# A change to a kernel

A Trainium2 kernel in Tile for eight cores. Each change is traced through the code before it is run; then its result is given, and at the end why.

## The inputs

From the reference program:

~~~python
kernel_name = 'mk_adj_resnorm_d2_adj_r2_9b1f3f'
~~~

The reference program's inputs, by name, type and shape, before any split over the cores:

~~~text
x: bfloat16 [8, 1024, 256]
adj: bfloat16 [1024, 1024]
L0_gnn_W: bfloat16 [256, 256]
L0_gnn_a: bfloat16 [512, 1]
L0_gnn_beta: bfloat16 [1]
L1_gnn_w3_w: bfloat16 [256, 512]
L1_gnn_w3_b: bfloat16 [256]
L1_gnn_u3_w: bfloat16 [256, 256]
L1_gnn_u3_b: bfloat16 [256]
L1_gnn_w4_w: bfloat16 [256, 512]
L1_gnn_w4_b: bfloat16 [256]
L1_gnn_w5_w: bfloat16 [256, 512]
L1_gnn_w5_b: bfloat16 [256]
L1_gnn_u5_w: bfloat16 [256, 256]
L1_gnn_u5_b: bfloat16 [256]
~~~

## The kernel

This version passes the check below.

~~~python
import concourse.bass as bass
import concourse.tile as tile
from concourse import mybir
from concourse.masks import make_identity
F32 = mybir.dt.float32
BF = mybir.dt.bfloat16
HF = mybir.dt.float16
AF = mybir.ActivationFunctionType
OP = mybir.AluOpType
ET = mybir.EngineType
P = 128
N = 1024
D = 256
T = 8
H = 512
EPS = 1e-5
LAST_CHUNKS = [(0, 512), (512, 256), (768, 256)]
def input_shard_spec():
    return {"x": (("core_a", "core_b", "hbm"), None, None)}
def kernel(tc, ins, outs):
    nc = tc.nc
    x = ins["x"][0]
    adj = ins["adj"]
    out = outs[0]
    groups = [list(range(8))]
    with (
        tc.sbuf_pool(name="const", bufs=1) as cst,
        tc.sbuf_pool(name="state", bufs=1) as st,
        tc.sbuf_pool(name="work", bufs=2) as wk,
        tc.sbuf_pool(name="att", bufs=3) as at,
        tc.sbuf_pool(name="small", bufs=6) as sm,
    ):
        x_nat = cst.tile([P, T, D], BF, name="x_nat")
        xr = x.rearrange("(t p) d -> p t d", p=P)
        wext = cst.tile([P, 2, D + 1], BF, name="wext")
        arow = cst.tile([P, 512], BF, name="arow")
        nc.sync.dma_start(out=x_nat[:, 0:4], in_=xr[:, 0:4])
        nc.scalar.dma_start(out=wext[:, :, 0:D], in_=ins["L0_gnn_W"].rearrange("(k p) f -> p k f", p=P))
        nc.scalar.dma_start(out=arow[:], in_=ins["L0_gnn_a"].rearrange("f o -> o f").broadcast_to([P, 512]))
        nc.sync.dma_start(out=x_nat[:, 4:8], in_=xr[:, 4:8])
        adj_nat = [cst.tile([P, N], BF, name=f"adj{t}") for t in range(T)]
        nc.sync.dma_start(out=adj_nat[0][:], in_=adj[0:P, :])
        pid = nc.sync.partition_id()
        adj_own = cst.tile([P, N], BF, name="adj_own")
        nc.sync.dma_start(out=adj_own[:], in_=adj[bass.ds(pid * P, P), :])
        for t in range(1, T):
            nc.sync.dma_start(out=adj_nat[t][:], in_=adj[t * P:(t + 1) * P, :])
        beta = cst.tile([P, 1], BF, name="beta")
        nc.gpsimd.dma_start(out=beta[:], in_=ins["L0_gnn_beta"].rearrange("(o f) -> o f", o=1).broadcast_to([P, 1]))
        braw = cst.tile([P, 5, 2], BF, name="braw")
        for k, nm in enumerate(("L1_gnn_w3_b", "L1_gnn_u3_b", "L1_gnn_w4_b", "L1_gnn_w5_b", "L1_gnn_u5_b")):
            nc.gpsimd.dma_start(out=braw[:, k, :], in_=ins[nm].rearrange("(o p) -> p o", p=P))
        wraw = {}
        for nm, w in (("L1_gnn_w4_w", 512), ("L1_gnn_u3_w", 256), ("L1_gnn_w5_w", 512), ("L1_gnn_u5_w", 256), ("L1_gnn_w3_w", 512)):
            wraw[nm] = cst.tile([P, 2, w], BF, name="raw_" + nm)
            nc.sync.dma_start(out=wraw[nm][:], in_=ins[nm].rearrange("(o p) i -> p o i", p=P))
        ident = cst.tile([P, P], BF, name="ident")
        make_identity(nc, ident[:])
        nident = cst.tile([P, P], BF, name="nident")
        nc.vector.tensor_scalar(nident[:], ident[:], -1.0, None, OP.mult)
        warm = cst.tile([P, H], BF, name="warm")
        nc.vector.memset(warm[:], 0.0)
        nhalf = cst.tile([P, 4], F32, name="nhalf")
        nc.vector.memset(nhalf[:], -0.5)
        betaf = cst.tile([P, 1], F32, name="betaf")
        bias_r = cst.tile([P, 2], F32, name="bias_r")
        bias_z = cst.tile([P, 2], F32, name="bias_z")
        bias_h = cst.tile([P, 2], F32, name="bias_h")
        adjT_own = cst.tile([P, T, P], BF, name="adjT_own")
        adjT = cst.tile([P, T, T, P], BF, name="adjT")
        wT = {k: cst.tile([P, 2, D], BF, name="wT_" + k) for k in ("w4", "u3", "d3", "w5", "u5")}
        xT = cst.tile([P, 2, N], BF, name="xT")
        hext = cst.tile([P, T, D], BF, name="hext")
        s1 = cst.tile([P, T], F32, name="s1")
        s1_02 = cst.tile([P, T], F32, name="s1_02")
        s2b08 = cst.tile([P, N], HF, name="s2b08")
        s2b02 = cst.tile([P, N], HF, name="s2b02")
        hN = [st.tile([P, T, D], BF, name=f"hN{s}") for s in range(3)]
        hT = [st.tile([P, 2, N], BF, name=f"hT{s}") for s in range(3)]
        every = [st.tile([P, 8, w // P, D], BF, name=f"every{i}") for i, (_, w) in enumerate(LAST_CHUNKS)]
        with tc.psum_pool(name="psb", bufs=2) as psB, tc.psum_pool(name="psa", bufs=1) as psA, tc.manual_schedule(engines={ET.PE}):
            wp = psB.tile([P, H], F32, tag="hp", name="wp")
            for q in range(6):
                nc.tensor.matmul(wp[:], warm[:, 0:P], warm[:], start=True, stop=True)
            wa = cst.tile([P, 2, 2], F32, name="wa")
            wa2b = cst.tile([P, 2, P], BF, name="wa2b")
            for a in (1, 0):
                for k in range(2):
                    scr = wk.tile([P, D], F32, name="scr")
                    nc.vector.tensor_tensor_reduce(scr[:], wext[:, k, 0:D], arow[:, a * D:(a + 1) * D], 1.0, 0.0, OP.mult, OP.add, wa[:, k, a:a + 1])
                    if a:
                        nc.vector.tensor_copy(wa2b[:, k, :], wa[:, k, 1:2].broadcast_to([P, P]))
                    else:
                        nc.vector.tensor_copy(wext[:, k, D:D + 1], wa[:, k, 0:1])
            for c in range(2):
                px = psB.tile([P, 2, H], BF, tag="tr", name="px")
                for k in range(2):
                    for q in range(4):
                        nc.tensor.transpose(px[:, k, q * P:(q + 1) * P], x_nat[:, 4 * c + q, k * P:(k + 1) * P], ident[:])
                if c == 0:
                    nc.vector.tensor_copy(xT[:, :, 0:H], px[:])
                else:
                    nc.scalar.copy(xT[:, :, H:N], px[:])
            for c in range(2):
                cs = slice(c * H, (c + 1) * H)
                p2 = psB.tile([P, H], F32, tag="hp", name="p2")
                for k in range(2):
                    nc.tensor.matmul(p2[:], wa2b[:, k, :], xT[:, k, cs], start=k == 0, stop=k == 1)
                nc.vector.tensor_scalar(s2b08[:, cs], p2[:], 0.8, None, OP.mult)
                nc.scalar.mul(s2b02[:, cs], p2[:], 0.2)
            def x_times_w(t):
                ph = psA.tile([P, D + 1], F32, tag=f"acc{t % 2}{t // 2 % 2}", name="ph")
                for k in range(2):
                    nc.tensor.matmul(ph[:], xT[:, k, t * P:(t + 1) * P], wext[:, k, :], start=k == 0, stop=k == 1)
                nc.vector.tensor_copy(s1[:, t:t + 1], ph[:, D:D + 1])
                nc.vector.tensor_scalar(s1_02[:, t:t + 1], ph[:, D:D + 1], 0.2, None, OP.mult)
                nc.scalar.copy(hext[:, t, :], ph[:, 0:D])
            for t in range(T):
                x_times_w(t)
            def own_adjacency():
                pt = psB.tile([P, T, P], BF, tag="tr", name="pt")
                for mt in range(T):
                    nc.tensor.transpose(pt[:, mt, :], adj_own[:, mt * P:(mt + 1) * P], ident[:])
                nc.scalar.copy(adjT_own[:], pt[:])
                with tc.collective(replica_groups=groups, shared_outs=[adjT[:]], sems=1) as cc:
                    (rs,) = cc.sems
                    inc = cc.remote_dma_broadcast_einops(adjT[:], adjT_own[:], remote_sem=rs, repeat="R p t n -> S p R t n")
                    cc.wait_inc(rs, inc, acquire=[adjT[:]])
            own_adjacency()
            nc.gpsimd.tensor_copy(betaf[:], beta[:])
            nc.gpsimd.tensor_tensor(bias_z[:], braw[:, 0, :], braw[:, 1, :], OP.add)
            nc.gpsimd.tensor_tensor(bias_r[:], braw[:, 2, :], braw[:, 1, :], OP.add)
            nc.gpsimd.tensor_tensor(bias_h[:], braw[:, 3, :], braw[:, 4, :], OP.add)
            spec = {
                "w4": [("L1_gnn_w4_w", 0, 1), ("L1_gnn_w4_w", 1, 1)],
                "u3": [("L1_gnn_u3_w", 0, 1)],
                "w5": [("L1_gnn_w5_w", 0, 1), ("L1_gnn_w5_w", 1, 1)],
                "u5": [("L1_gnn_u5_w", 0, 1)],
                "d3": [("L1_gnn_w3_w", 0, 1), ("L1_gnn_w3_w", 1, 1), ("L1_gnn_w4_w", 0, -1), ("L1_gnn_w4_w", 1, -1)],
            }
            def weights(key, slot):
                pw = psA.tile([P, 2, D], F32, tag=slot, name="pw")
                terms = spec[key]
                for ik in range(2):
                    for o in range(2):
                        for q, (nm, half, sg) in enumerate(terms):
                            nc.tensor.matmul(pw[:, ik, o * P:(o + 1) * P], wraw[nm][:, o, half * D + ik * P:half * D + (ik + 1) * P],
                                             ident[:] if sg > 0 else nident[:], start=q == 0, stop=q == len(terms) - 1)
                nc.scalar.copy(wT[key][:], pw[:])
            pes, peTs, dens, dgs = {}, {}, {}, {}
            def scores(t):
                lk = at.tile([P, N], HF, name="lk")
                nc.vector.tensor_scalar(lk[:], s2b08[:], s1[:, t:t + 1], s1_02[:, t:t + 1], OP.add, OP.max)
                nc.vector.tensor_tensor(lk[:], lk[:], s2b02[:], OP.add)
                e = at.tile([P, N], F32, name="e", bufs=2)
                mx = sm.tile([P, 1], F32, name="mx")
                nc.vector.tensor_tensor_reduce(e[:], lk[:], adj_nat[t][:], 1.0, -3.0e38, OP.mult, OP.max, mx[:])
                nmx = sm.tile([P, 1], F32, name="nmx")
                nc.gpsimd.tensor_scalar(nmx[:], mx[:], -1.0, None, OP.mult)
                pe = at.tile([P, N], BF, name="pe")
                den = sm.tile([P, 1], F32, name="den")
                nc.scalar.activation(pe[:], e[:], AF.Exp, bias=nmx[:], accum_out=den[:])
                rden = sm.tile([P, 1], F32, name="rden")
                nc.vector.reciprocal(rden[:], den[:])
                dg = at.tile([P, P], BF, name="dg")
                nc.vector.tensor_scalar(dg[:], ident[:], den[:], betaf[:], OP.mult, OP.mult)
                pes[t], dens[t], dgs[t] = pe, rden, dg
            def turn(t):
                ptr = psB.tile([P, T, P], BF, tag="tr", name="ptr")
                for j in range(T):
                    nc.tensor.transpose(ptr[:, j, :], pes[t][:, j * P:(j + 1) * P], ident[:])
                peT = at.tile([P, T, P], BF, name="peT")
                nc.scalar.copy(peT[:], ptr[:])
                peTs[t] = peT
            def attend(t):
                hp = psB.tile([P, D], F32, tag="hp", name="hp")
                nc.tensor.matmul(hp[:], dgs[t][:], hext[:, t, :], start=True, stop=False)
                for j in range(T):
                    nc.tensor.matmul(hp[:], peTs[t][:, j, :], hext[:, j, :], start=False, stop=j == T - 1)
                ex = at.tile([P, D], F32, name="ex")
                nc.scalar.activation(ex[:], hp[:], AF.Exp, scale=dens[t][:])
                rx = at.tile([P, D], F32, name="rx")
                nc.scalar.activation(rx[:], hp[:], AF.Relu, scale=dens[t][:])
                y = at.tile([P, D], F32, name="y")
                nc.vector.scalar_tensor_tensor(y[:], ex[:], 1.0, rx[:], OP.min, OP.add)
                nc.gpsimd.tensor_tensor(y[:], y[:], x_nat[:, t, :], OP.add)
                ag = sm.tile([P, 1, 2], F32, name="ag")
                rs = rstd(nc, sm, [y[:]], ag, nhalf)
                nb = sm.tile([P, 1], F32, name="nb")
                nc.vector.scalar_tensor_tensor(nb[:], ag[:, 0, 0:1], -1.0, rs[:, 0:1], OP.mult, OP.mult)
                nc.scalar.activation(hN[0][:, t, :], y[:], AF.Identity, bias=nb[:], scale=rs[:, 0:1])
            acc = []
            def first_adj(t):
                if not acc:
                    acc.extend([[psA.tile([P, H], F32, tag=f"acc{k}{c}", name=f"acc{k}{c}") for c in range(2)] for k in range(2)])
                phT = psB.tile([P, 2, P], BF, tag="tr", name="phT")
                for k in range(2):
                    nc.tensor.transpose(phT[:, k, :], hN[0][:, t, k * P:(k + 1) * P], ident[:])
                nc.vector.tensor_copy(hT[0][:, :, t * P:(t + 1) * P], phT[:])
                for k in range(2):
                    for c in range(2):
                        adj_mm(nc, acc, hN[0], adjT, t, k, c)
            for t in range(T + 3):
                if t < T:
                    scores(t)
                    turn(t)
                if t == 1:
                    for q, key in enumerate(("w4", "u3", "w5", "u5")):
                        weights(key, f"acc{q % 2}{q // 2}")
                if t == 2:
                    weights("d3", "acc00")
                if 1 <= t <= T:
                    attend(t - 1)
                if t >= 3:
                    first_adj(t - 3)
            aT = [[wk.tile([P, H], BF, tag=f"aT{k}{c}", name=f"aT{k}{c}") for c in range(2)] for k in range(2)]
            for c in range(2):
                evac(nc, aT, acc, c)
            for s in range(3):
                last = s == 2
                chunks = LAST_CHUNKS if last else [(0, H), (H, H)]
                pend = []
                for ci, (n0, w) in enumerate(chunks):
                    gates(tc, nc, psB, wk, sm, s, ci, n0, w, wT, hT, aT, bias_r, bias_z, bias_h, last, pend,
                          lambda i, hn: turn_back(tc, nc, psA, wk, sm, s, i, chunks[i], hn, hN, ident, nhalf, last, every, out, groups))
                if not last:
                    acc = [[psA.tile([P, H], F32, tag=f"acc{k}{c}", name=f"acc{k}{c}") for c in range(2)] for k in range(2)]
                    for t in range(4):
                        for k in range(2):
                            for c in range(2):
                                adj_mm(nc, acc, hN[s + 1], adjT, t, k, c)
                    while pend:
                        pend.pop(0)(psB, "tr")
                    aT = [[wk.tile([P, H], BF, tag=f"aT{k}{c}", name=f"aT{k}{c}") for c in range(2)] for k in range(2)]
                    for c in range(2):
                        for t in range(4, 8):
                            for k in range(2):
                                adj_mm(nc, acc, hN[s + 1], adjT, t, k, c)
                        evac(nc, aT, acc, c)
                else:
                    while pend:
                        pend.pop(0)(psB, "tr")
def gates(tc, nc, psB, wk, sm, s, ci, n0, w, wT, hT, aT, bias_r, bias_z, bias_h, last, pend, finish):
    ns = slice(n0, n0 + w)
    c, q0 = n0 // H, n0 % H
    qs = slice(q0, q0 + w)
    h = hT[s]
    r = wk.tile([P, 2, w], BF, tag="r", name="r")
    z = wk.tile([P, 2, w], BF, tag="z", name="z")
    rh = wk.tile([P, 2, w], BF, tag="rh", name="rh")
    hv = wk.tile([P, 2, w], BF, tag="hv", name="hv")
    zh = wk.tile([P, 2, w], BF, tag="zh", name="zh")
    if last:
        hb = wk.tile([P, 2, w], BF, tag="hb", name="hb")
        nc.gpsimd.tensor_tensor(hb[:], h[:, :, ns], hT[0][:, :, ns], OP.add)
        hn = wk.tile([P, 2, w], BF, tag="hn", name="hn")
        hn_ap, base = hn, hb
    else:
        hn_ap, base = hT[s + 1][:, :, ns], h[:, :, ns]
    pr = [psB.tile([P, w], F32, tag=("tr", "hp")[f], name=f"pr{f}") for f in range(2)]
    fs = [slice(f * P, (f + 1) * P) for f in range(2)]
    for f in range(2):
        for k in range(2):
            nc.tensor.matmul(pr[f][:], wT["u3"][:, k, fs[f]], h[:, k, ns], start=k == 0, stop=False)
    for f in range(2):
        for k in range(2):
            nc.tensor.matmul(pr[f][:], wT["w4"][:, k, fs[f]], aT[k][c][:, qs], start=False, stop=k == 1)
        nc.scalar.activation(r[:, f, :], pr[f][:], AF.Sigmoid, bias=bias_r[:, f:f + 1])
        nc.vector.tensor_tensor(rh[:, f, :], r[:, f, :], h[:, f, ns], OP.mult)
    ph = [psB.tile([P, w], F32, tag=("tr", "hp")[f], name=f"ph{f}") for f in range(2)]
    for f in range(2):
        for k in range(2):
            nc.tensor.matmul(ph[f][:], wT["w5"][:, k, fs[f]], aT[k][c][:, qs], start=k == 0, stop=False)
    for f in range(2):
        for k in range(2):
            nc.tensor.matmul(pr[f][:], wT["d3"][:, k, fs[f]], aT[k][c][:, qs], start=False, stop=k == 1, skip_group_check=True)
        nc.scalar.activation(z[:, f, :], pr[f][:], AF.Sigmoid, bias=bias_z[:, f:f + 1])
        nc.vector.tensor_tensor(zh[:, f, :], z[:, f, :], h[:, f, ns], OP.mult)
        nc.vector.tensor_tensor(zh[:, f, :], base[:, f, :], zh[:, f, :], OP.subtract)
    while pend:
        pend.pop(0)(None, None)
    for f in range(2):
        for k in range(2):
            nc.tensor.matmul(ph[f][:], wT["u5"][:, k, fs[f]], rh[:, k, :], start=False, stop=k == 1)
        nc.scalar.activation(hv[:, f, :], ph[f][:], AF.Tanh, bias=bias_h[:, f:f + 1])
        nc.vector.tensor_tensor(hv[:, f, :], z[:, f, :], hv[:, f, :], OP.mult)
        nc.vector.tensor_tensor(hn_ap[:, f, :], hv[:, f, :], zh[:, f, :], OP.add)
    pend.append(lambda pool, tag: finish(ci, hn_ap)(pool, tag))
def turn_back(tc, nc, psA, wk, sm, s, ci, chunk, hn, hN, ident, nhalf, last, every, out, groups):
    n0, w = chunk
    nt = w // P
    def run(pool, tag):
        pool, tag = (psA, f"acc1{ci % 2}") if pool is None else (pool, tag)
        pn = pool.tile([P, nt, D], BF, tag=tag, name="pn")
        for k in range(2):
            for q in range(nt):
                nc.tensor.transpose(pn[:, q, k * P:(k + 1) * P], hn[:, k, q * P:(q + 1) * P], ident[:])
        if not last:
            nc.vector.tensor_copy(hN[s + 1][:, n0 // P:n0 // P + nt, :], pn[:])
            return
        og = wk.tile([P, nt, D], BF, tag="og", name="og")
        ag = sm.tile([P, nt, 2], F32, tag="agl", name="agl")
        rs = rstd(nc, sm, [pn[:, q, :] for q in range(nt)], ag, nhalf)
        for q in range(nt):
            nc.vector.tensor_scalar(og[:, q, :], pn[:, q, :], ag[:, q, 0:1], rs[:, q:q + 1], OP.subtract, OP.mult)
        ev = every[ci]
        with tc.collective(replica_groups=groups, shared_outs=[ev[:]], sems=1) as cc:
            (sem,) = cc.sems
            inc = cc.remote_dma_broadcast_einops(ev[:], og[:], remote_sem=sem, repeat="R p t d -> S p R t d")
            cc.wait_inc(sem, inc, acquire=[ev[:]])
        for b in range(8):
            (nc.sync if b % 2 else nc.scalar).dma_start(
                out=out[b, n0:n0 + w, :].rearrange("(t p) d -> p t d", p=P), in_=ev[:, b])
    return run
def adj_mm(nc, acc, hn, adjT, t, k, c):
    nc.tensor.matmul(acc[k][c][:], hn[:, t, k * P:(k + 1) * P], adjT[:, 4 * c:4 * c + 4, t, :], start=t == 0, stop=t == T - 1)
def evac(nc, aT, acc, c):
    nc.scalar.copy(aT[0][c][:], acc[0][c][:])
    nc.vector.tensor_copy(aT[1][c][:], acc[1][c][:])
def rstd(nc, sm, srcs, ag, nhalf):
    n = len(srcs)
    bn = sm.tile([P, n, 6], F32, tag=f"bn{n}", name="bn")
    for q, src in enumerate(srcs):
        nc.vector.bn_stats(bn[:, q, :], src)
        nc.vector.bn_aggr(ag[:, q, :], bn[:, q, :])
    ve = sm.tile([P, n], F32, tag=f"ve{n}", name="ve")
    nc.gpsimd.tensor_scalar(ve[:], ag[:, :, 1], EPS, None, OP.add)
    rs = sm.tile([P, n], F32, tag=f"rs{n}", name="rs")
    nc.gpsimd.tensor_tensor(rs[:], ve[:], nhalf[:, 0:n], OP.pow)
    return rs
~~~

## The check

Each version is built for the chip and then run in the instruction-level simulator with its race detector on. The run must end, and the outputs must be finite and agree with the reference within bounds. A version can fail by a data race, a semaphore race, a deadlock, NaN or inf, wrong values, a read of memory that it has not written, or a refusal by the build. The simulator fills memory that was never written with NaN and refuses most reads of bytes that still belong to an earlier tile. Tile gives a tile its slot at its first write; tiles of one tag take their slots in the order in which the code first writes them, while other ready work may be reordered; a deadlock over slots is found when the kernel is built.

## Change 1, to the kernel above

~~~diff
--- before.py
+++ after.py
@@ -1,6 +1,9 @@
+from contextlib import ExitStack
 import concourse.bass as bass
 import concourse.tile as tile
 from concourse import mybir
+from concourse.kernels.custom_comms.operand import get_peer_info
+from concourse.libnrt import ArmIdentity
 from concourse.masks import make_identity
 F32 = mybir.dt.float32
 BF = mybir.dt.bfloat16
@@ -77,8 +80,8 @@
         s2b02 = cst.tile([P, N], HF, name="s2b02")
         hN = [st.tile([P, T, D], BF, name=f"hN{s}") for s in range(3)]
         hT = [st.tile([P, 2, N], BF, name=f"hT{s}") for s in range(3)]
-        every = [st.tile([P, 8, w // P, D], BF, name=f"every{i}") for i, (_, w) in enumerate(LAST_CHUNKS)]
-        with tc.psum_pool(name="psb", bufs=2) as psB, tc.psum_pool(name="psa", bufs=1) as psA, tc.manual_schedule(engines={ET.PE}):
+        every = [st.tile([P, 7, w // P, D], BF, name=f"every{i}") for i, (_, w) in enumerate(LAST_CHUNKS)]
+        with tc.psum_pool(name="psb", bufs=2) as psB, tc.psum_pool(name="psa", bufs=1) as psA, tc.manual_schedule(engines={ET.PE}), ExitStack() as stack:
             wp = psB.tile([P, H], F32, tag="hp", name="wp")
             for q in range(6):
                 nc.tensor.matmul(wp[:], warm[:, 0:P], warm[:], start=True, stop=True)
@@ -218,11 +221,14 @@
                 evac(nc, aT, acc, c)
             for s in range(3):
                 last = s == 2
+                cc = None
+                if last:
+                    cc = stack.enter_context(tc.collective(replica_groups=groups, shared_outs=[e[:] for e in every], sems=len(LAST_CHUNKS)))
                 chunks = LAST_CHUNKS if last else [(0, H), (H, H)]
                 pend = []
                 for ci, (n0, w) in enumerate(chunks):
                     gates(tc, nc, psB, wk, sm, s, ci, n0, w, wT, hT, aT, bias_r, bias_z, bias_h, last, pend,
-                          lambda i, hn: turn_back(tc, nc, psA, wk, sm, s, i, chunks[i], hn, hN, ident, nhalf, last, every, out, groups))
+                          lambda i, hn: turn_back(tc, nc, psA, wk, sm, s, i, chunks[i], hn, hN, ident, nhalf, last, every, out, cc))
                 if not last:
                     acc = [[psA.tile([P, H], F32, tag=f"acc{k}{c}", name=f"acc{k}{c}") for c in range(2)] for k in range(2)]
                     for t in range(4):
@@ -286,7 +292,7 @@
         nc.vector.tensor_tensor(hv[:, f, :], z[:, f, :], hv[:, f, :], OP.mult)
         nc.vector.tensor_tensor(hn_ap[:, f, :], hv[:, f, :], zh[:, f, :], OP.add)
     pend.append(lambda pool, tag: finish(ci, hn_ap)(pool, tag))
-def turn_back(tc, nc, psA, wk, sm, s, ci, chunk, hn, hN, ident, nhalf, last, every, out, groups):
+def turn_back(tc, nc, psA, wk, sm, s, ci, chunk, hn, hN, ident, nhalf, last, every, out, cc):
     n0, w = chunk
     nt = w // P
     def run(pool, tag):
@@ -303,15 +309,25 @@
         rs = rstd(nc, sm, [pn[:, q, :] for q in range(nt)], ag, nhalf)
         for q in range(nt):
             nc.vector.tensor_scalar(og[:, q, :], pn[:, q, :], ag[:, q, 0:1], rs[:, q:q + 1], OP.subtract, OP.mult)
-        ev = every[ci]
-        with tc.collective(replica_groups=groups, shared_outs=[ev[:]], sems=1) as cc:
-            (sem,) = cc.sems
-            inc = cc.remote_dma_broadcast_einops(ev[:], og[:], remote_sem=sem, repeat="R p t d -> S p R t d")
-            cc.wait_inc(sem, inc, acquire=[ev[:]])
+        gather(tc, nc, cc, ci, og, every[ci])
         for b in range(8):
             (nc.sync if b % 2 else nc.scalar).dma_start(
-                out=out[b, n0:n0 + w, :].rearrange("(t p) d -> p t d", p=P), in_=ev[:, b])
+                out=out[b, n0:n0 + w, :].rearrange("(t p) d -> p t d", p=P), in_=og[:] if b == 0 else every[ci][:, b - 1])
     return run
+def gather(tc, nc, cc, ci, og, ev):
+    arms = [ArmIdentity(k, n=128) for k in range(128)]
+    at = {a.logical: a for a in arms}
+    def route(a):
+        return get_peer_info(a.pa, at[a.logical - a.logical % 8].pa)
+    for arm in tc.SwitchCoreId([ET.Pool], n=128):
+        rank = arm.logical % 8
+        if rank:
+            to = route(arm)
+            cc.remote_dma(ev[:, rank - 1], og[:], remote_sem=cc.sems[ci], pid=to.peer_pid, routing_id=to.peer_routing_id, dma_engine_mask=to.peer_dma_mask)
+        else:
+            total = sum(bin(route(at[arm.logical + r]).peer_dma_mask).count("1") for r in range(1, 8))
+            cc.wait_entry_barrier(synchronizes=[ev[:]])
+            cc.wait_inc(cc.sems[ci], total, acquire=[ev[:]])
 def adj_mm(nc, acc, hn, adjT, t, k, c):
     nc.tensor.matmul(acc[k][c][:], hn[:, t, k * P:(k + 1) * P], adjT[:, 4 * c:4 * c + 4, t, :], start=t == 0, stop=t == T - 1)
 def evac(nc, aT, acc, c):
~~~

### Trace

1. The diff, hunk by hunk.
   - Imports: `ExitStack`, `get_peer_info`, `ArmIdentity`.
   - `every[i]` goes from `[P, 8, w // P, D]` to `[P, 7, w // P, D]`. An `ExitStack` joins the `with` of the PSUM pools.
   - For `s == 2` one collective is entered, with all three `every` tiles as `shared_outs` and three semaphores. It replaces one collective per chunk.
   - `turn_back` takes `cc` instead of `groups`.
   - The broadcast and its `wait_inc` become `gather(...)`. The eight output DMAs now read `og` for `b == 0` and `every[ci][:, b - 1]` otherwise.
   - `gather` is new: a switch on the Pool engine over 128 arms, with `remote_dma` for ranks 1 to 7 and a barrier and a wait for rank 0.

2. Names and lifetimes. `stack` is the last item in its `with`, so it unwinds before the manual schedule and the PSUM pools. `cc` is `None` for s = 0 and 1, where `run` returns at `if not last` before `gather`. For s = 2 it is set before the chunk loop. The lambda binds `cc` late, but `while pend:` empties the list within the same pass of `s`, so every call sees its own pass's value. `og`, `ci` and `every` all exist at the call. This closes.

3. Shapes. The chunks are (0, 512), (512, 256) and (768, 256), so `nt` is 4, 2 and 2. `og` is `[128, nt, 256]`, and `ev[:, rank - 1]` is `[128, nt, 256]` for rank − 1 from 0 to 6. `every[ci][:, b - 1]` for b = 1..7 also uses 0 to 6. No index leaves the seven slots. Space shrinks: per partition, 7·4·256·2 = 14336 bytes replace 16384 for chunk 0, and 7168 replace 8192 for each of the others.

4. Semaphores. Could the three chunks meet one another's increments? The send uses `remote_sem=cc.sems[ci]` and the wait uses `cc.wait_inc(cc.sems[ci], total, ...)`, with `sems=len(LAST_CHUNKS)` = 3. Chunk 0 uses semaphore 0, chunk 1 semaphore 1 and chunk 2 semaphore 2, so a late increment of one chunk cannot satisfy another's wait.

   Rank 0's `total` sums the set bits of `route(at[arm.logical + r]).peer_dma_mask` for r = 1..7. The sender with that logical number passes the same `route(arm).peer_dma_mask` as `dma_engine_mask`. The Trainium skill's DMA page says that each participating engine posts a strongly ordered +1 after its data, which agrees with a count of mask bits. What `remote_dma` itself adds to a remote semaphore is not printed.

5. Destination. `at[a.logical - a.logical % 8]` is the first member of each group of eight. For logical 3 it is 0; for logical 13 it is 8. All of ranks 1..7 address rank 0 and no other core. The rank-0 index `arm.logical + r` runs from 1 to 7 in the first group and from 121 to 127 in the last, inside the 128 arms.

6. Entry. Could a sender write into rank 0 before rank 0 is ready? Rank 0 executes `cc.wait_entry_barrier(synchronizes=[ev[:]])`. The senders call only `cc.remote_dma`, whose handling of the barrier is not printed. `every` lives in the `state` pool with `bufs=1`, has its own names, and each tile is filled once per run, so no earlier local user of those bytes appears. The printed lines do not establish a data fault here.

7. Reuse of `og`. The tag `og` has two slots, so chunk 2's `og` takes chunk 0's. Chunk 0's readers are the remote send on ranks 1..7 and the output DMA for `b == 0`. Both are issued on a tile that Tile tracks, and its release depends on all accessors. Whether `cc.remote_dma` registers its source read is inside the builder, and nothing printed contradicts it.

8. Who writes `ev` on each core before it is read? On rank 0, seven senders fill slots 0..6, and `wait_inc(..., acquire=[ev[:]])` precedes the output DMAs. For b = 3 the read is slot 2, filled by rank 3; for b = 7 it is slot 6, filled by rank 7; b = 0 reads local `og`. Rank 0's output is complete and correctly placed.

   On rank 5 the arm taken is `if rank:`. It sends its `og` to slot 4 of rank 0's `ev` and executes nothing else. No other core routes a write to rank 5, because step 5 fixes every destination at rank 0. No memset, copy or local DMA writes `every` anywhere in the kernel. The old broadcast wrote all eight slots on every core; that write is gone.

9. Are the output DMAs confined to rank 0? The loop `for b in range(8):` stands after `gather` in `run`, outside `SwitchCoreId`, so every core executes it. On rank 5, b = 0 writes its own `og`, batch 5's data, into `out[0]`, and b = 1..7 read `every[ci][:, 0..6]`, which nothing has written there. The pattern holds for chunks 0, 1 and 2 alike: 21 DMA reads per core on seven cores touch bytes with no producer, and the bytes hold the simulator's NaN fill. No wait could change this, since no write exists to wait for.

10. Could this be harmless? Only if the run tolerates such reads and the comparison looks at rank 0's `out` alone. `out = outs[0]` is taken on every core and no output shard spec is printed. If `out` were memory shared by all cores, the result would be worse, with several cores writing one batch. The rest, on rank 0, traces clean.

11. Weighing. The semaphore counts, indices and names hold. One fault is certain on every schedule: ranks 1..7 read `every` tiles that nothing fills on those cores. It comes before any comparison; the NaN in their outputs would only follow from it. The forecast is a read of unwritten memory. The main doubt is whether the outputs of the non-receiving cores count.

Verdict before the run: it reads memory that it has not written, or goes out of bounds (chance of passing: 37 in 100).

### Result

The version read memory that it had not written, or went out of bounds.

~~~text
concourse.bass_interp.WorkerFailure: Worker process crashed during simulation: 4 (exit code 1)
Worker 4 raised RuntimeError: Attempt to read data for sbuf tensor every0_188 (id: 52) accessed memory that's uninitialized
~~~

## Trying a fix

Steps 8 and 9 found this fault. Worker 4 is a sending core, and `every0_188` is its `every[0]`, which no core fills; the output loop behind the join still reads it. The reads belong in the receiving arm, behind its `wait_inc`.

~~~diff
--- before.py
+++ after.py
@@ -310,10 +310,7 @@
         for q in range(nt):
             nc.vector.tensor_scalar(og[:, q, :], pn[:, q, :], ag[:, q, 0:1], rs[:, q:q + 1], OP.subtract, OP.mult)
-        gather(tc, nc, cc, ci, og, every[ci])
-        for b in range(8):
-            (nc.sync if b % 2 else nc.scalar).dma_start(
-                out=out[b, n0:n0 + w, :].rearrange("(t p) d -> p t d", p=P), in_=og[:] if b == 0 else every[ci][:, b - 1])
+        gather(tc, nc, cc, ci, og, every[ci], out, n0, w)
     return run
-def gather(tc, nc, cc, ci, og, ev):
+def gather(tc, nc, cc, ci, og, ev, out, n0, w):
     arms = [ArmIdentity(k, n=128) for k in range(128)]
     at = {a.logical: a for a in arms}
@@ -329,4 +326,7 @@
             cc.wait_entry_barrier(synchronizes=[ev[:]])
             cc.wait_inc(cc.sems[ci], total, acquire=[ev[:]])
+            for b in range(8):
+                nc.gpsimd.dma_start(
+                    out=out[b, n0:n0 + w, :].rearrange("(t p) d -> p t d", p=P), in_=og[:] if b == 0 else ev[:, b - 1])
 def adj_mm(nc, acc, hn, adjT, t, k, c):
     nc.tensor.matmul(acc[k][c][:], hn[:, t, k * P:(k + 1) * P], adjT[:, 4 * c:4 * c + 4, t, :], start=t == 0, stop=t == T - 1)
~~~

Only a core whose rank is 0 now reads `ev`, after its announced count, so the unwritten reads vanish in all three chunks. The DMAs move to the Pool queue, the engine of this switch. The main risk is that the check compares every core's `out`, which seven cores now leave unwritten. A smaller one is that the count or the reuse of `og` hides a second fault. Chance of passing: 52 in 100.

The patched version passed the check.

The pass confirms that the fault is gone: only rank 0 reads `ev`, inside its arm after `wait_inc`. It also shows that the check accepts an `out` that the seven sending cores leave unwritten. The patch cures the fault and keeps the gather, but gives up issuing the stores on the sync and scalar queues: all eight now stand on the Pool queue. The patched version was not run on a chip.

## Why change 1 failed

The deciding rule is the check's own: bytes never written may as a rule not be read. A wait cannot supply them, since here `wait_inc` only declares a count, and the other arms are padded up to the largest count without any data arriving. Before the change, the broadcast filled all eight slots on every core ahead of the same loop. On a chip (not run) ranks 1..7 of the failing version would likely store stale bytes in their own outputs while rank 0 stays correct.

The trace in hindsight. The forecast was right, and by the real cause. Steps 8 and 9 decided it, and both hold. Recounted: 14336, 16384, 7168 and 8192 bytes, arms 121 to 127, and 7 × 3 = 21 reads all hold.

Steps 4, 6 and 7 left open what `remote_dma` does with semaphores, the entry barrier and its source read; the patched version's pass shows no fault there in the simulator. Step 10's doubt is settled in two parts: the read itself was refused before any comparison, and the patched version passed although its sending cores store nothing in `out`.

To carry over. When an all-core broadcast becomes a gather to one core, check whether the reads after it still run on every core; if they do, name a writer of those bytes on a core that only sends.
